# A change to a kernel

A Trainium2 kernel in raw Bass. Each change is traced through the code before it is run; then its result is given, and at the end why.

## The inputs

The reference program's inputs, by name, type and shape:

~~~text
x: float32 [8, 1024, 256]
adj: float32 [1024, 1024]
L0_gnn_weight: float32 [256, 256]
L0_gnn_bias: float32 [256]
L1_gnn_weight: float32 [256, 256]
L1_gnn_bias: float32 [256]
L2_gnn_w_qkv: float32 [256, 768]
L2_gnn_w_proj: float32 [256, 256]
L2_gnn_b_proj: float32 [256]
L2_gnn_ln_gamma: float32 [256]
L2_gnn_ln_beta: float32 [256]
L3_gnn_Wq: float32 [256, 256]
L3_gnn_bq: float32 [256]
L3_gnn_Wk: float32 [256, 256]
L3_gnn_bk: float32 [256]
L3_gnn_Wv: float32 [256, 256]
L3_gnn_bv: float32 [256]
L3_gnn_Wo: float32 [256, 256]
L3_gnn_bo: float32 [256]
~~~

## The kernel

This version passes the check below. Parts that the changes do not touch are left out, as marked.

~~~python
from contextlib import ExitStack
import concourse.bass as bass
from concourse import mybir
F32 = mybir.dt.float32
F32R = mybir.dt.float32r
ALU = mybir.AluOpType
ACT = mybir.ActivationFunctionType
AX_X = mybir.AxisListType.X
P = 128
EPS = 1e-5
HEADS = 8
BIG = 3.0e38
def wait_apart(eng, begun, sem, value):
    value = value if isinstance(value, int) else eng.to_reg(value)
    eng.wait_ge(begun, 1)
    eng.wait_ge(sem, value)
def make_identity(nc, pool, ident, made):
    nc.gpsimd.memset(ident[:], 0.0).then_inc(made, 1)
    pool.wait_ge(made, 1)
    nc.gpsimd.affine_select(out=ident[:], in_=ident[:], compare_op=ALU.not_equal, fill=1.0, base=0,
                            pattern=[[-1, P]], channel_multiplier=1).then_inc(made, 1)
def graph_phase(nc, a, x_mid, mask):
    B, N, D = a["x"].shape
    NT, DC = N // P, D // P
    HALF = N // 2
    HT = HALF // P
    SLOTS = 4
    ROUNDS = B // SLOTS
    YG = 2 * DC
    with ExitStack() as ctx:
        def sb(name, shape, dt=F32):
            return ctx.enter_context(nc.sbuf_tensor("g_" + name, shape, dt))
        def sem(name):
            return ctx.enter_context(nc.semaphore("g_" + name))
# ... lines 35 to 58 left out
        ps = [ctx.enter_context(nc.psum_tensor(f"g_ps{i}", [P, 512], F32)) for i in range(8)]
        y_ps, w_ps = ps[:4], ps[4:]
        made = sem("made")
        adj_in = [sem(f"adj_in{i}") for i in range(2)]
        w_in = sem("w_in")
# ... lines 64 to 86 left out
        AT = 2 * NT
        def job_of(m):
            return m % 4 // 2, 2 * (m // 4) + m % 2, m % 2
        def x_rows(dram, batch):
            return dram[batch].rearrange("(t p) d -> p t d", p=P)
        @block.sync
        def _(sp):
# ... lines 94 to 111 left out
        @block.tensor
        def _(pe):
            mm = nc.tensor.matmul
            pe.wait_ge(made, 2)
            for n in range(AT):
                m, nh = n % NT, n // NT
                pe.wait_ge(adj_in[nh], 16 * HT)
                if n >= 8:
                    pe.wait_ge(at_free, n - 7)
                for i in range(HT):
                    last = nc.tensor.transpose(ps[n % 8][:, i * P:(i + 1) * P],
                                               mask[:, nh * HT + i, m * P:(m + 1) * P], ident[:])
                last.then_inc(at_mm, 1)
            def split_product(out, stat, mov, first, final):
                (s_hi, s_lo), (m_hi, m_lo) = stat, mov
                mm(out, s_hi, m_hi, start=first, stop=False)
                mm(out, s_hi, m_lo, start=False, stop=False)
                return mm(out, s_lo, m_hi, start=False, stop=final)
            def y_group(job, g, s):
                nh, c = g // DC, g % DC
                pe.wait_ge(y_free, 4 * job + g + 1)
                for m in range(NT):
                    stat = (h_hi[s][:, m, c * P:(c + 1) * P], h_lo[s][:, m, c * P:(c + 1) * P])
                    mov = (adjT_hi[:, m, nh * HALF:(nh + 1) * HALF], adjT_lo[:, m, nh * HALF:(nh + 1) * HALF])
                    last = split_product(y_ps[g][:], stat, mov, m == 0, m == NT - 1)
                last.then_inc(y_mm, 1)
            def w_blocks(job, layer, qs):
                for q in qs:
                    pe.wait_ge(y_free, 4 * job + DC * (q // 2 + 1) + 4)
                    pe.wait_ge(w_free, 4 * job + q + 1)
                    for i in range(2):
                        t = 2 * q + i
                        for c in range(DC):
                            stat = (yT_hi[:, c, t * P:(t + 1) * P], yT_lo[:, c, t * P:(t + 1) * P])
                            mov = (w_hi[:, layer, c, :], w_lo[:, layer, c, :])
                            last = split_product(w_ps[q][:, i * D:(i + 1) * D], stat, mov, c == 0, c == DC - 1)
                    last.then_inc(w_mm, 1)
            pe.wait_ge(at_free, AT)
            pe.wait_ge(w_split, 1)
            with pe.Fori(0, ROUNDS) as rnd:
                for m in range(8):
                    job = 8 * rnd + m
                    layer, _, s = job_of(m)
                    pe.wait_ge(h_done, job + 1)
                    y_group(job, 0, s)
                    if m > 0:
# ... lines 158 to 180 left out
        @block.gpsimd
        def _(pool):
            make_identity(nc, pool, ident, made)
            nc.gpsimd.memset(half_neg[:], -0.5).then_inc(made, 1)
            pool.wait_ge(made, 3)
            chain = 0
            for job in range(8 * ROUNDS):
                layer, s, _ = job_of(job % 8)
                pool.wait_ge(mv_done, job + 1)
                nc.gpsimd.tensor_scalar(var_eps[:], mv[:, :, 1], EPS, None, ALU.add).then_inc(ln_chain, 1)
                pool.wait_ge(ln_chain, chain + 1)
                nc.gpsimd.tensor_tensor(rstd[:], var_eps[:], half_neg[:], op=ALU.pow).then_inc(ln_chain, 1)
                if layer:
                    pool.wait_ge(ln_chain, chain + 2)
                    nc.gpsimd.tensor_tensor(rstd[:], rstd[:], deg_is[:], op=ALU.mult).then_inc(ln_chain, 1)
                chain += 2 + layer
                if job == 1:
                    pool.wait_ge(deg_done, NT)
                    nc.gpsimd.tensor_scalar(deg_floor[:], deg[:], 1e-30, None, ALU.max).then_inc(r_chain, 1)
                    nc.gpsimd.tensor_scalar(deg_pos[:], deg[:], 0.0, None, ALU.is_gt).then_inc(r_chain, 1)
                    pool.wait_ge(r_chain, 2)
                    nc.gpsimd.tensor_tensor(deg_is[:], deg_floor[:], half_neg[:], op=ALU.pow).then_inc(r_chain, 1)
                    pool.wait_ge(r_chain, 3)
                    nc.gpsimd.tensor_tensor(deg_is[:], deg_is[:], deg_pos[:], op=ALU.mult).then_inc(r_chain, 1)
                    pool.wait_ge(r_chain, 4)
                pool.wait_ge(hn_done, job + 1)
                if job == 0:
                    pool.wait_ge(w_in, 64)
                nc.gpsimd.tensor_tensor(x_sb[s][:], x_sb[s][:],
                                        bias[:, layer:layer + 1, :].to_broadcast([P, NT, D]), op=ALU.add).then_inc(xb_done, 1)
        @block.vector
        def _(dve):
            def rstd_steps(job):
                return 2 * (job + 1) + 2 * (job // 4) + max(0, job % 4 - 1)
            def ln_stats(job):
                layer, s, _ = job_of(job % 8)
                if layer == 0:
                    dve.wait_ge(x_in[s], 16 * (job // 8 + 1))
                else:
                    dve.wait_ge(w_free, 4 * job)
                for t in range(NT):
                    nc.vector.bn_stats(stats[:, t, :], x_sb[s][:, t, :]).then_inc(stat_done, 1)
                dve.wait_ge(stat_done, 8 * job + 8)
                for t in range(NT):
                    last = nc.vector.bn_aggr(mv[:, t, :], stats[:, t, :])
                last.then_inc(mv_done, 1)
# ... lines 227 to 244 left out
            def y_lo(job, g):
                nh, c = g // DC, g % DC
                dve.wait_ge(y_hi_done, 4 * job + g + 1)
                cols = slice(nh * HALF, (nh + 1) * HALF)
                nc.vector.tensor_tensor(yT_lo[:, c, cols], y_ps[g][:], yT_hi[:, c, cols].bitcast(F32),
                                        op=ALU.subtract).then_inc(y_free, 1)
            def add_out(job, qs):
                layer, s, _ = job_of(job % 8)
                dve.wait_ge(xb_done, job + 1)
                for q in qs:
                    dve.wait_ge(w_mm, 4 * job + q + 1)
                    for i in range(2):
                        t = 2 * q + i
                        last = nc.vector.scalar_tensor_tensor(
                            out=x_sb[s][:, t, :], in0=w_ps[q][:, i * D:(i + 1) * D],
                            scalar=deg_is[:, t:t + 1] if layer else 1.0, in1=x_sb[s][:, t, :],
                            op0=ALU.mult, op1=ALU.add)
                    last.then_inc(w_free, 1)
# ... lines 263 to 272 left out
            for t in range(NT):
                nc.vector.memset(spare[:, t:t + 1], 0.0).then_inc(y_free if t < 4 else w_free, 1)
            jobs = 8 * ROUNDS
            for job in range(jobs):
# ... lines 277 to 294 left out
UNITS = 64
EARLY = [(5, ("norm", 3)), (6, ("turn", 0)), (8, ("out", 0)), (9, ("turn", 1)), (11, ("out", 1)),
         (12, ("turn", 2)), (14, ("out", 2)), (15, ("turn", 3)), (17, ("out", 3))]
MID = [(18, ("qk", 1, 0, 0)), (20, ("qk", 1, 1, 0)), (21, ("norm", 0)), (22, ("qk", 1, 0, 1)),
       (24, ("qk", 1, 1, 1)), (37, ("norm", 1)), (53, ("norm", 2))]
NEXT = [(38, ("h", 0, 0)), (39, ("h", 0, 1)), (40, ("h", 1, 0)), (41, ("h", 1, 1)),
        (43, ("v", 0)), (45, ("v", 1)), (46, ("v", 2)), (48, ("v", 3)),
        (50, ("qk", 0, 0, 0)), (51, ("qk", 0, 1, 0)), (54, ("qk", 0, 0, 1)), (55, ("qk", 0, 1, 1))]
PER_JOB = len(EARLY) + len(MID) + len(NEXT)
def blocks_of(first, core, more):
    table = sorted((EARLY if not first else []) + (MID if core else []) + (NEXT if more else []))
    skip = len(EARLY) if first else 0
    return {step: (skip + i, what) for i, (step, what) in enumerate(table)}
def attention_phase(nc, a, x_mid, x_mid2, out, mask):
    B, N, D = a["x"].shape
    NT, DC = N // P, D // P
    HD = D // HEADS
    HALF = N // 2
    HT = HALF // P
    JOBS = 2 * B
    SCALE = float(HD) ** -0.5
    GH = P // HD
    RING = 4
    XE = 3
    with ExitStack() as ctx:
        def sb(name, shape, dt=F32):
            return ctx.enter_context(nc.sbuf_tensor("t_" + name, shape, dt))
        def sem(name):
            return ctx.enter_context(nc.semaphore("t_" + name))
        def pb(name, width):
            return ctx.enter_context(nc.psum_tensor("t_" + name, [P, width], F32))
# ... lines 326 to 341 left out
        T = [sb(f"T{i}", [P, N]) for i in range(RING)]
        PT = [sb(f"PT{i}", [P, 4, NT, P]) for i in range(2)]
# ... lines 344 to 365 left out
        g_ps = pb("g_ps", 512)
        made = sem("made")
        raw_in = [sem(f"raw_in{i}") for i in range(2)]
        bias_in = sem("bias_in")
# ... lines 370 to 386 left out
        tr_done = [sem(f"tr_done{i}") for i in range(2)]
        pt_done = [sem(f"pt_done{i}") for i in range(2)]
        av_done = sem("av_done")
        ot_done = sem("ot_done")
        rinv_done = sem("rinv_done")
# ... lines 392 to 405 left out
        FIRST_BLOCKS = len(NEXT)
        def block_at(job, k):
            return PER_JOB * job + FIRST_BLOCKS - len(EARLY) + k
        def jobs(eng, body):
            body(0, 0, None, 0)
            with eng.Fori(1, B - 1) as job:
                body(job, 0, 0, 0)
            body(B - 1, 0, 0, 1)
            body(B, 1, 0, 1)
            with eng.Fori(B + 1, JOBS - 1) as job:
                body(job, 1, 1, 1)
            body(JOBS - 1, 1, 1, None)
        def tail_block(k):
            return block_at(JOBS, k) - len(NEXT)
        def x_of(layer, batch):
            return (x_mid, x_mid2)[layer][batch]
        @block.sync
        def _(sp):
# ... lines 424 to 437 left out
            def load_head(job, h, slot_free, staged):
                s, rows = h % 2, slice((h % GH) * HD, (h % GH + 1) * HD)
                if slot_free is not None:
                    wait_apart(sp, raw_in[0], s_done, slot_free)
                if staged is not None:
                    sp.wait_ge(g_free, staged)
                for part in range(4):
                    dst = slice(part * HD, (part + 1) * HD)
                    sp.dma_start(q4[s][dst, :].bitcast(F32), (st_hi, st_lo)[part // 2][0][rows, :].bitcast(F32)).then_inc(head_in[s], 16)
                    sp.dma_start(k4[s][dst, :].bitcast(F32), (st_hi, st_lo)[part % 2][1][rows, :].bitcast(F32)).then_inc(head_in[s], 16)
            def load_xe(job, layer, p):
                batch = job - B * layer
                sp.dma_start(xe[p % XE][:], x_of(layer, batch)[2 * p * P:2 * (p + 1) * P, :]
                             .rearrange("(t p) d -> p t d", p=P)).then_inc(xe_in[p], 16)
            def store(job, layer, p, n):
                batch = job - B * layer
                if layer == 0:
                    wait_apart(sp, raw_in[0], epi_done, 4 * job + p + 1)
                else:
                    wait_apart(sp, raw_in[0], g_free, n + 1)
                sp.dma_start((x_mid2, out)[layer][batch, 2 * p * P:2 * (p + 1) * P, :]
                             .rearrange("(t p) d -> p t d", p=P), xe[p % XE][:]).then_inc(x_stored, 16)
            def after_store(job, p):
                wait_apart(sp, raw_in[0], x_stored, 16 * (4 * job + p + 1))
            def body(job, layer, before, after):
                table = blocks_of(before is None, True, after is not None)
                at = {what: block_at(job, k) for k, what in table.values()}
                if before is not None:
                    for p in range(XE):
                        load_xe(job - 1, before, p)
                if after is not None:
                    wait_apart(sp, raw_in[0], v_moved, job + 1)
                    sp.dma_start(xa[:], x_of(after, job + 1 - B * after).rearrange("(t p) d -> p t d", p=P)).then_inc(xa_in, 16)
                load_head(job, 2, UNITS * job + 8, None)
                if before is not None:
                    store(job - 1, before, 0, at[("out", 0)])
                    after_store(job - 1, 0)
                    load_xe(job - 1, before, 3)
                load_head(job, 3, UNITS * job + 16, None)
                if before is not None:
                    store(job - 1, before, 1, at[("out", 1)])
                    store(job - 1, before, 2, at[("out", 2)])
                    store(job - 1, before, 3, at[("out", 3)])
                for h in range(4, HEADS):
                    load_head(job, h, UNITS * job + 8 * (h - 1), at[("qk", 1, 1, 1)] + 1 if h == 4 else None)
                if before is not None:
                    after_store(job - 1, 3)
                if after is not None:
                    load_head(job + 1, 0, UNITS * job + 56, at[("qk", 0, 1, 1)] + 1)
                    load_head(job + 1, 1, UNITS * job + 64, None)
            load_head(0, 0, None, FIRST_BLOCKS)
            load_head(0, 1, None, None)
            jobs(sp, body)
            table = blocks_of(False, False, False)
            at = {what: tail_block(k) for k, what in table.values()}
            for p in range(XE):
                load_xe(JOBS - 1, 1, p)
            for p in range(4):
                store(JOBS - 1, 1, p, at[("out", p)])
                if p == 0:
                    after_store(JOBS - 1, p)
                    load_xe(JOBS - 1, 1, XE)
            after_store(JOBS - 1, 3)
        @block.tensor
        def _(pe):
            mm = nc.tensor.matmul
            def split_product(dst, stat, mov, first, final):
                (s_hi, s_lo), (m_hi, m_lo) = stat, mov
                mm(dst, s_hi, m_hi, start=first, stop=False)
                mm(dst, s_hi, m_lo, start=False, stop=False)
                return mm(dst, s_lo, m_hi, start=False, stop=final)
            def scores(job, u, wait):
                job, u = (job + 1, u - UNITS) if u >= UNITS else (job, u)
                h, qt = u // NT, u % NT
                if qt == 0:
                    pe.wait_ge(head_in[h % 2], 128 * (4 * job + h // 2 + 1))
                if wait is not None:
                    pe.wait_ge(t_done, wait)
                for half in range(2):
                    cols = slice(half * HALF, (half + 1) * HALF)
                    last = mm(s_ps[u % 2][:, cols], q4[h % 2][:, qt * P:(qt + 1) * P], k4[h % 2][:, cols],
                              start=True, stop=True)
                last.then_inc(s_done, 1)
            def transposes(job, u):
                pe.wait_ge(p_done, UNITS * job + u + 1)
                for half in range(2):
                    pe.wait_ge(pt_done[half], UNITS * job + u + 1)
                    for i in range(HT):
                        kt = half * HT + i
                        last = nc.tensor.transpose(pt_ps[half][:, i * P:(i + 1) * P],
                                                   T[u % RING][:, kt * P:(kt + 1) * P], ident[:])
                    last.then_inc(tr_done[half], 1)
            def values(job, u):
                if u % 2 == 0:
                    return
                gr = u // 4 - 1 if u >= 4 else UNITS // 4 - 1
                h, col = gr // 2, gr % 4
                if u % 4 == 1:
                    pe.wait_ge(pt_done[0], UNITS * job + u)
                    pe.wait_ge(pt_done[1], UNITS * job + u)
                    if gr == UNITS // 8:
                        pe.wait_ge(v_moved, job + 1)
                    if col == 0:
                        pair_no = 4 * job + gr // 4 if u >= 4 else 4 * job - 1
                        if not (isinstance(job, int) and pair_no == 0):
                            pe.wait_ge(ot_done, pair_no)
                for kt in range(NT // 2 * (u % 4 // 2), NT // 2 * (u % 4 // 2 + 1)):
                    for j in range(4):
                        last = mm(ot_ps[j * HD:(j + 1) * HD, col * P:(col + 1) * P],
                                  v_sb[:, kt, h * HD:(h + 1) * HD], PT[gr % 2][:, j, kt, :],
                                  start=kt == 0, stop=kt == NT - 1)
                last.then_inc(av_done, 1)
            def one_block(n, what, layer, job_of_h):
                if not (isinstance(n, int) and n == 0):
                    pe.wait_ge(g_free, n)
                kind = what[0]
                if kind == "norm":
                    for i in range(4):
                        last = nc.tensor.transpose(g_ps[:, i * P:(i + 1) * P], ot_sb[:, i * P:(i + 1) * P], ident[:])
                elif kind == "turn":
                    for i in range(4):
                        t, c = 2 * what[1] + i // DC, i % DC
                        last = nc.tensor.transpose(g_ps[:, i * P:(i + 1) * P], o_sb[:, t, c * P:(c + 1) * P], ident[:])
                elif kind == "out":
                    for i in range(2):
                        for c in range(DC):
                            at = slice((DC * i + c) * P, (DC * i + c + 1) * P)
                            cols = slice(3 * D, 4 * D)
                            last = split_product(g_ps[:, i * D:(i + 1) * D], (oT_hi[:, at], oT_lo[:, at]),
                                                 (w_hi[layer][:, c, cols], w_lo[layer][:, c, cols]), c == 0, c == DC - 1)
                elif kind == "h":
                    c, nh = what[1:]
                    pe.wait_ge(hn_done, 8 * job_of_h + 4 * nh + 4)
                    for i in range(HT):
                        last = nc.tensor.transpose(g_ps[:, i * P:(i + 1) * P],
                                                   xa[:, nh * HT + i, c * P:(c + 1) * P], ident[:])
                elif kind == "qk":
                    g, w, nh = what[1:]
                    cols, toks = slice(w * D + g * P, w * D + (g + 1) * P), slice(nh * HALF, (nh + 1) * HALF)
                    for c in range(DC):
                        last = split_product(g_ps[:], (w_hi[layer][:, c, cols], w_lo[layer][:, c, cols]),
                                             (hT_hi[:, c, toks], hT_lo[:, c, toks]), c == 0, c == DC - 1)
                else:
                    cols = slice(2 * D, 3 * D)
                    for i in range(2):
                        toks = slice((2 * what[1] + i) * P, (2 * what[1] + i + 1) * P)
                        for c in range(DC):
                            last = split_product(g_ps[:, i * D:(i + 1) * D], (hT_hi[:, c, toks], hT_lo[:, c, toks]),
                                                 (w_hi[layer][:, c, cols], w_lo[layer][:, c, cols]), c == 0, c == DC - 1)
                last.then_inc(g_mm, 1)
            def body(job, layer, before, after):
                table = blocks_of(before is None, True, after is not None)
                for u in range(UNITS):
                    if u + 2 < UNITS or after is not None:
                        scores(job, u + 2, UNITS * job + u + 1)
                    if u in table:
                        k, what = table[u]
                        lay = before if (u, what) in EARLY else after if (u, what) in NEXT else layer
                        if what[0] == "norm":
                            pe.wait_ge(ot_done, 4 * job + what[1] + 1 if what[1] < 3 else 4 * job)
                        one_block(block_at(job, k), what, lay, job + 1)
                    transposes(job, u)
                    if u >= 4 or before is not None:
                        values(job, u)
            pe.wait_ge(made, 3)
            for n, (_, what) in enumerate(NEXT):
                if n == 4:
                    pe.wait_ge(w_split, 1)
                one_block(n, what, 0, 0)
            pe.wait_ge(w_split, 2)
            scores(0, 0, None)
            scores(0, 1, None)
            jobs(pe, body)
            for u in range(4):
                values(JOBS, u)
            for k, what in blocks_of(False, False, False).values():
                if what[0] == "norm":
                    pe.wait_ge(ot_done, 4 * JOBS)
                one_block(tail_block(k), what, 1, None)
        @block.scalar
        def _(act):
            copy = nc.scalar.activation
            def hi_part(n, what, layer, job):
                kind = what[0]
                if kind == "h":
                    c, nh = what[1:]
                    act.wait_ge(g_mm, n + 1)
                    copy(hT_hi[:, c, nh * HALF:(nh + 1) * HALF], g_ps[:], ACT.Relu).then_inc(h_hi_done, 1)
                elif kind == "qk":
                    g, w, nh = what[1:]
                    if not (g == 0 and isinstance(job, int) and job == 0):
                        for s in range(2):
                            act.wait_ge(head_in[s], 128 * (4 * job + 2 * g))
                    act.wait_ge(g_mm, n + 1)
                    copy(st_hi[w][:, nh * HALF:(nh + 1) * HALF], g_ps[:], ACT.Identity,
                         bias=b_qk[:, layer, w, g:g + 1]).then_inc(qk_hi_done, 1)
                elif kind == "turn":
                    act.wait_ge(g_mm, n + 1)
                    copy(oT_hi[:], g_ps[:], ACT.Copy).then_inc(oT_hi_done, 1)
            def exp(job, u):
                job, u = (job + 1, u - UNITS) if u >= UNITS else (job, u)
                act.wait_ge(t_done, UNITS * job + u + 1)
                nc.scalar.activation(T[u % RING][:], T[u % RING][:], ACT.Exp, bias=low[:, u % RING:u % RING + 1],
                                     scale=-1.0, accum_out=rsum[:, u:u + 1]).then_inc(p_done, 1)
            def copy_pt(job, u, half):
                act.wait_ge(tr_done[half], UNITS * job + u + 1)
                copy(PT[u // 4 % 2][:, u % 4, half * HT:(half + 1) * HT, :],
                     pt_ps[half][:].rearrange("p (k q) -> p k q", k=HT), ACT.Copy).then_inc(pt_done[half], 1)
            def copy_ot(after):
                act.wait_ge(av_done, after)
                copy(ot_sb[:], ot_ps[:], ACT.Copy).then_inc(ot_done, 1)
            def weights_hi(layer):
                act.wait_ge(raw_in[layer], (32, 64)[layer])
                raw = PT[layer][:].rearrange("p a b c -> p (a b c)")[:, 0:2 * 4 * D].rearrange("p (c o) -> p c o", c=DC)
                copy(w_hi[layer][:, :, 0:D], raw[:, :, 0:D], ACT.Copy, scale=-SCALE).then_inc(w_hi_done, 1)
                copy(w_hi[layer][:, :, D:], raw[:, :, D:], ACT.Copy).then_inc(w_hi_done, 1)
            weights_hi(0)
            act.wait_ge(bias_done, 2)
            for n, (_, what) in enumerate(NEXT):
                hi_part(n, what, 0, 0)
                if n == 3:
                    weights_hi(1)
            exp(0, 0)
            def body(job, layer, before, after):
                table = blocks_of(before is None, True, after is not None)
                for u in range(UNITS):
                    if u % 16 == 4 and (u >= 20 or before is not None):
                        copy_ot((UNITS * job + u - 4) // 2 if isinstance(job, int) else UNITS // 2 * job + (u - 4) // 2)
                    if u + 1 < UNITS or after is not None:
                        exp(job, u + 1)
                    if u in table:
                        k, what = table[u]
                        in_next = (u, what) in NEXT
                        hi_part(block_at(job, k), what, after if in_next else layer, job + 1 if in_next else job)
                    copy_pt(job, u, 0)
                    if u % 4 == 3:
                        copy_pt(job, u, 1)
            jobs(act, body)
            copy_ot(UNITS // 2 * JOBS)
            for k, what in blocks_of(False, False, False).values():
                hi_part(tail_block(k), what, 1, None)
        @block.vector
        def _(dve):
            def masked(job, u, layer):
                job, u = (job + 1, u - UNITS) if u >= UNITS else (job, u)
                qt = u % NT
                if layer == 1 and isinstance(job, int) and job == B:
                    dve.wait_ge(mask3_done, qt + 1)
                wait_apart(dve, made, s_done, UNITS * job + u + 1)
                nc.vector.tensor_tensor_reduce(out=T[u % RING][:], in0=s_ps[u % 2][:], in1=mask[:, qt, :],
                                               scale=1.0, scalar=3.4e38, op0=ALU.add, op1=ALU.min,
                                               accum_out=low[:, u % RING:u % RING + 1]).then_inc(t_done, 1)
            def finish_block(n, what, layer, job):
                kind = what[0]
                if kind == "h":
                    c, nh = what[1:]
                    cols = slice(nh * HALF, (nh + 1) * HALF)
                    dve.wait_ge(h_hi_done, 4 * job + 2 * c + nh + 1)
                    nc.vector.scalar_tensor_tensor(out=hT_lo[:, c, cols], in0=g_ps[:], scalar=0.0,
                                                   in1=hT_hi[:, c, cols].bitcast(F32),
                                                   op0=ALU.max, op1=ALU.subtract).then_inc(g_free, 1)
                elif kind == "qk":
                    g, w, nh = what[1:]
                    cols = slice(nh * HALF, (nh + 1) * HALF)
                    dve.wait_ge(qk_hi_done, 8 * job + 4 * g + 2 * nh + w + 1)
                    nc.vector.scalar_tensor_tensor(out=st_lo[w][:, cols], in0=g_ps[:], scalar=b_qk[:, layer, w, g:g + 1],
                                                   in1=st_hi[w][:, cols].bitcast(F32),
                                                   op0=ALU.add, op1=ALU.subtract).then_inc(g_free, 1)
                elif kind == "v":
                    tiles = slice(2 * what[1], 2 * what[1] + 2)
                    dve.wait_ge(g_mm, n + 1)
                    for g, dst in enumerate((v_sb, xa)):
                        src = g_ps[:].rearrange("p (t d) -> p t d", t=2)[:, :, g * P:(g + 1) * P]
                        if layer == 0:
                            last = nc.vector.tensor_copy(dst[:, tiles, 0:P], src)
                        else:
                            last = nc.vector.tensor_tensor(dst[:, tiles, 0:P], src,
                                                           b_v[:, :, g * P:(g + 1) * P].to_broadcast([P, 2, P]),
                                                           op=ALU.add)
                    last.then_inc(g_free, 1)
                elif kind == "norm":
                    pr = what[1]
                    cols = slice(16 * pr, 16 * pr + 16)
                    dve.wait_ge(g_mm, n + 1)
                    nc.vector.reciprocal(rinv[:, cols], rsum[:, cols]).then_inc(rinv_done, 1)
                    dve.wait_ge(rinv_done, 4 * job + pr + 1)
                    nc.vector.tensor_tensor(
                        o_sb[:, :, 2 * pr * HD:(2 * pr + 2) * HD].rearrange("p t (h d) -> p h t d", h=2),
                        g_ps[:].rearrange("p (h t d) -> p h t d", h=2, t=NT),
                        rinv[:, cols].rearrange("p (h t o) -> p h t o", h=2, o=1).to_broadcast([P, 2, NT, HD]),
                        op=ALU.mult).then_inc(g_free, 1)
                elif kind == "turn":
                    dve.wait_ge(oT_hi_done, 4 * job + what[1] + 1)
                    nc.vector.tensor_tensor(oT_lo[:], g_ps[:], oT_hi[:].bitcast(F32), op=ALU.subtract).then_inc(g_free, 1)
                elif layer == 0:
                    p = what[1]
                    b = p % 2
                    dve.wait_ge(g_mm, n + 1)
                    nc.vector.tensor_tensor(proj[b][:], g_ps[:].rearrange("p (t d) -> p t d", t=2),
                                            b_out[0][:].to_broadcast([P, 2, D]), op=ALU.add).then_inc(g_free, 1)
                    dve.wait_ge(g_free, n + 1)
                    for i in range(2):
                        nc.vector.bn_stats(stats2[b][:, i, :], proj[b][:, i, :]).then_inc(stat2_done, 1)
                    wait_apart(dve, made, stat2_done, 8 * job + 2 * p + 2)
                    for i in range(2):
                        last = nc.vector.bn_aggr(mv2[b][:, i, :], stats2[b][:, i, :])
                    last.then_inc(mv2_done, 1)
                else:
                    p = what[1]
                    dve.wait_ge(xe_biased, 4 * job + p + 1)
                    dve.wait_ge(g_mm, n + 1)
                    nc.vector.tensor_tensor(xe[p % XE][:], g_ps[:].rearrange("p (t d) -> p t d", t=2),
                                            xe[p % XE][:], op=ALU.add).then_inc(g_free, 1)
            def add_ln(job, p):
                b = p % 2
                dve.wait_ge(rstd2_done, 4 * job + p + 1)
                dve.wait_ge(proj_added, 4 * job + p + 1)
                for i in range(2):
                    nc.vector.scalar_tensor_tensor(out=proj[b][:, i, :], in0=proj[b][:, i, :], scalar=mv2[b][:, i, 0:1],
                                                   in1=gamma[:, 0, :], op0=ALU.subtract, op1=ALU.mult).then_inc(ln2_part, 1)
                dve.wait_ge(ln2_part, 8 * job + 2 * p + 2)
                for i in range(2):
                    last = nc.vector.scalar_tensor_tensor(out=xe[p % XE][:, i, :], in0=proj[b][:, i, :],
                                                          scalar=rstd2[b][:, i:i + 1], in1=xe[p % XE][:, i, :],
                                                          op0=ALU.mult, op1=ALU.add)
                last.then_inc(epi_done, 1)
            def copy_pt(job, u):
                dve.wait_ge(tr_done[1], UNITS * job + u + 1)
                nc.vector.tensor_copy(PT[u // 4 % 2][:, u % 4, HT:, :],
                                      pt_ps[1][:].rearrange("p (k q) -> p k q", k=HT)).then_inc(pt_done[1], 1)
            def ln_stats(job, t):
                if t == 0:
                    dve.wait_ge(xa_in, 16 * job + 16)
                nc.vector.bn_stats(stats[:, t, :], xa[:, t, :]).then_inc(stat_done, 1)
            def ln_mean(job):
                wait_apart(dve, made, stat_done, 8 * job + 8)
                for t in range(NT):
                    last = nc.vector.bn_aggr(mv[:, t, :], stats[:, t, :])
                last.then_inc(mv_done, 1)
            def norm(job, t):
                if t == 0:
                    wait_apart(dve, made, ln_chain, 2 * job + 2)
                nc.vector.tensor_scalar(xa[:, t, :], xa[:, t, :], mv[:, t, 0:1], rstd[:, t:t + 1],
                                        ALU.subtract, ALU.mult).then_inc(hn_done, 1)
            def weights_lo(layer):
                raw = PT[layer][:].rearrange("p a b c -> p (a b c)")[:, 0:2 * 4 * D].rearrange("p (c o) -> p c o", c=DC)
                dve.wait_ge(w_hi_done, 2 * layer + 2)
                nc.vector.scalar_tensor_tensor(out=w_lo[layer][:, :, 0:D], in0=raw[:, :, 0:D], scalar=-SCALE,
                                               in1=w_hi[layer][:, :, 0:D].bitcast(F32), op0=ALU.mult, op1=ALU.subtract)
                nc.vector.tensor_tensor(w_lo[layer][:, :, D:], raw[:, :, D:], w_hi[layer][:, :, D:].bitcast(F32),
                                        op=ALU.subtract).then_inc(w_split, 1)
            for t in range(NT):
                ln_stats(0, t)
            ln_mean(0)
            weights_lo(0)
            for t in range(NT):
                norm(0, t)
            dve.wait_ge(bias_done, 2)
            for n, (_, what) in enumerate(NEXT):
                finish_block(n, what, 0, 0)
                if n == 7:
                    weights_lo(1)
            for half in range(2):
                nc.vector.memset(spare[:, half:half + 1], 0.0).then_inc(pt_done[half], 1)
            masked(0, 0, 0)
            masked(0, 1, 0)
            def body(job, layer, before, after):
                table = blocks_of(before is None, True, after is not None)
                for u in range(UNITS):
                    if u + 2 < UNITS or after is not None:
                        masked(job, u + 2, layer if u + 2 < UNITS else after)
                    if u in table:
                        k, what = table[u]
                        early, in_next = (u, what) in EARLY, (u, what) in NEXT
                        finish_block(block_at(job, k), what, before if early else after if in_next else layer,
                                     job - 1 if early else job + 1 if in_next else job)
                    if u % 4 != 3:
                        copy_pt(job, u)
                    if before == 0 and (u - 2, ("out", (u - 10) // 3)) in EARLY:
                        add_ln(job - 1, (u - 10) // 3)
                    if after is not None:
                        if 25 <= u < 25 + NT:
                            ln_stats(job + 1, u - 25)
                        if u == 25 + NT:
                            ln_mean(job + 1)
                        if 34 <= u < 38:
                            norm(job + 1, 2 * (u - 34))
                            norm(job + 1, 2 * (u - 34) + 1)
            jobs(dve, body)
            for k, what in blocks_of(False, False, False).values():
                finish_block(tail_block(k), what, 1, JOBS - 1)
        @block.gpsimd
        def _(pool):
            make_identity(nc, pool, ident, made)
            nc.gpsimd.memset(half_neg[:], -0.5).then_inc(made, 1)
            nc.gpsimd.memset(b_qk[:, 0], 0.0).then_inc(bias_done, 1)
            pool.wait_ge(bias_in, 144)
            nc.gpsimd.tensor_scalar(b_qk[:, 1, 0, :], b_qk[:, 1, 0, :], -SCALE, None, ALU.mult).then_inc(bias_done, 1)
            pool.wait_ge(made, 3)
            def row_scale(job):
                wait_apart(pool, made, mv_done, job + 1)
                nc.gpsimd.tensor_scalar(var_eps[:], mv[:, :, 1], EPS, None, ALU.add).then_inc(ln_chain, 1)
                pool.wait_ge(ln_chain, 2 * job + 1)
                nc.gpsimd.tensor_tensor(rstd[:], var_eps[:], half_neg[:], op=ALU.pow).then_inc(ln_chain, 1)
            def move_v(job):
                wait_apart(pool, made, g_free, FIRST_BLOCKS if isinstance(job, int) and job == 0 else block_at(job, 0))
                if not (isinstance(job, int) and job == 0):
                    wait_apart(pool, made, av_done, UNITS // 2 * job)
                nc.gpsimd.tensor_copy(v_sb[:, :, P:2 * P], xa[:, :, 0:P]).then_inc(v_moved, 1)
            def bias_xe(job, layer, p):
                pool.wait_ge(xe_in[p], 16 * (job + 1))
                nc.gpsimd.tensor_tensor(xe[p % XE][:], xe[p % XE][:], (beta, b_out[1])[layer][:].to_broadcast([P, 2, D]),
                                        op=ALU.add).then_inc(xe_biased, 1)
            def add_proj(job, p):
                b = p % 2
                wait_apart(pool, made, mv2_done, 4 * job + p + 1)
                nc.gpsimd.tensor_scalar(var2[:], mv2[b][:, :, 1], EPS, None, ALU.add).then_inc(var2_done, 1)
                pool.wait_ge(var2_done, 4 * job + p + 1)
                nc.gpsimd.tensor_tensor(rstd2[b][:], var2[:], half_neg[:, 0:2], op=ALU.pow).then_inc(rstd2_done, 1)
                pool.wait_ge(xe_biased, 4 * job + p + 1)
                nc.gpsimd.tensor_tensor(xe[p % XE][:], xe[p % XE][:], proj[b][:], op=ALU.add).then_inc(proj_added, 1)
            def epilogue(job, layer):
                for p in range(XE):
                    bias_xe(job, layer, p)
                for p in range(4):
                    if layer == 0:
                        add_proj(job, p)
                    if p == 0:
                        bias_xe(job, layer, XE)
            def mask3():
                for t in range(NT):
                    pool.wait_ge(t_done, UNITS * (B - 1) + UNITS - NT + t + 1)
                    pool.dma_start(mask[:, t, :], a["adj"][t * P:(t + 1) * P, :]).then_inc(mask_in[t], 16)
                for t in range(NT):
                    pool.wait_ge(mask_in[t], 16)
                    nc.gpsimd.tensor_scalar(mask[:, t, :], mask[:, t, :], 1.0, -1.0e9, ALU.subtract, ALU.mult)\
                        .then_inc(mask3_done, 1)
            row_scale(0)
            def body(job, layer, before, after):
                move_v(job)
                if before is not None:
                    epilogue(job - 1, before)
                if after is not None:
                    row_scale(job + 1)
                if layer != after and after is not None:
                    mask3()
            jobs(pool, body)
            epilogue(JOBS - 1, 1)
def build_program(nc, a, out):
    N = a["adj"].shape[0]
    B, _, D = a["x"].shape
    x_mid = nc.dram_tensor("x_after_graph_layers", (B, N, D), F32, kind="Internal").ap()
    x_mid2 = nc.dram_tensor("x_after_layer_2", (B, N, D), F32, kind="Internal").ap()
    with nc.sbuf_tensor("mask", [P, N // P, N], F32) as mask:
        graph_phase(nc, a, x_mid, mask)
        attention_phase(nc, a, x_mid, x_mid2, out, mask)
_INS = ["x", "adj", "L0_gnn_weight", "L0_gnn_bias", "L1_gnn_weight", "L1_gnn_bias", "L2_gnn_w_qkv",
        "L2_gnn_w_proj", "L2_gnn_b_proj", "L2_gnn_ln_gamma", "L2_gnn_ln_beta", "L3_gnn_Wq", "L3_gnn_bq",
        "L3_gnn_Wk", "L3_gnn_bk", "L3_gnn_Wv", "L3_gnn_bv", "L3_gnn_Wo", "L3_gnn_bo"]
def kernel(**inputs):
    import numpy as _np
    import concourse.bacc as _bacc
    from concourse import mybir as _mybir
    from concourse.bass_utils import run_bass_kernel_spmd as _run
    nc = _bacc.Bacc("TRN2", target_bir_lowering=False, num_devices=1)
    arrays, aps = {}, {}
    for name in _INS:
        arr = _np.ascontiguousarray(inputs[name])
        arrays["in_" + name] = arr
        aps[name] = nc.dram_tensor("in_" + name, arr.shape, _mybir.dt.from_np(arr.dtype), kind="ExternalInput").ap()
    out = nc.dram_tensor("out", inputs["x"].shape, _mybir.dt.float32, kind="ExternalOutput").ap()
    build_program(nc, aps, out)
    r = _run(nc, [arrays], core_ids=[0])
    return r.results[0]["out"]
~~~

## The check

Each version is built for the chip and then run in the instruction-level simulator with its race detector on. The run must end, and the outputs must be finite and agree with the reference within bounds. A version can fail by a data race, a semaphore race, a deadlock, NaN or inf, wrong values, a read of memory that it has not written, or a refusal by the build. The simulator fills memory that was never written with NaN and refuses most reads of bytes that still belong to an earlier tile.

## Change 1, to the kernel above

~~~diff
--- before.py
+++ after.py
@@ -528,11 +528,9 @@
                                                    T[u % RING][:, kt * P:(kt + 1) * P], ident[:])
                     last.then_inc(tr_done[half], 1)
             def values(job, u):
-                if u % 2 == 0:
-                    return
                 gr = u // 4 - 1 if u >= 4 else UNITS // 4 - 1
                 h, col = gr // 2, gr % 4
-                if u % 4 == 1:
+                if u % 4 == 0:
                     pe.wait_ge(pt_done[0], UNITS * job + u)
                     pe.wait_ge(pt_done[1], UNITS * job + u)
                     if gr == UNITS // 8:
@@ -541,7 +539,7 @@
                         pair_no = 4 * job + gr // 4 if u >= 4 else 4 * job - 1
                         if not (isinstance(job, int) and pair_no == 0):
                             pe.wait_ge(ot_done, pair_no)
-                for kt in range(NT // 2 * (u % 4 // 2), NT // 2 * (u % 4 // 2 + 1)):
+                for kt in range(2 * (u % 4), 2 * (u % 4) + 2):
                     for j in range(4):
                         last = mm(ot_ps[j * HD:(j + 1) * HD, col * P:(col + 1) * P],
                                   v_sb[:, kt, h * HD:(h + 1) * HD], PT[gr % 2][:, j, kt, :],
@@ -662,7 +660,7 @@
                 table = blocks_of(before is None, True, after is not None)
                 for u in range(UNITS):
                     if u % 16 == 4 and (u >= 20 or before is not None):
-                        copy_ot((UNITS * job + u - 4) // 2 if isinstance(job, int) else UNITS // 2 * job + (u - 4) // 2)
+                        copy_ot(UNITS * job + u - 4)
                     if u + 1 < UNITS or after is not None:
                         exp(job, u + 1)
                     if u in table:
@@ -673,7 +671,7 @@
                     if u % 4 == 3:
                         copy_pt(job, u, 1)
             jobs(act, body)
-            copy_ot(UNITS // 2 * JOBS)
+            copy_ot(UNITS * JOBS)
             for k, what in blocks_of(False, False, False).values():
                 hi_part(tail_block(k), what, 1, None)
         @block.vector
@@ -842,7 +840,7 @@
             def move_v(job):
                 wait_apart(pool, made, g_free, FIRST_BLOCKS if isinstance(job, int) and job == 0 else block_at(job, 0))
                 if not (isinstance(job, int) and job == 0):
-                    wait_apart(pool, made, av_done, UNITS // 2 * job)
+                    wait_apart(pool, made, av_done, UNITS * job)
                 nc.gpsimd.tensor_copy(v_sb[:, :, P:2 * P], xa[:, :, 0:P]).then_inc(v_moved, 1)
             def bias_xe(job, layer, p):
                 pool.wait_ge(xe_in[p], 16 * (job + 1))
~~~

### Trace

1. The diff, hunk by hunk.
- `values`, first hunk: the early return on even `u` goes; the waits on `pt_done`, `v_moved`, `ot_done` move from `u % 4 == 1` to `u % 4 == 0`.
- `values`, second hunk: the `kt` range becomes two values per call, in place of four per odd call; it touches `ot_ps`, `v_sb`, `PT[gr % 2]`, `av_done`.
- Scalar body: `copy_ot` waits `av_done` for `UNITS * job + u - 4`.
- Scalar tail: `copy_ot(UNITS * JOBS)`.
- `move_v`: `av_done` threshold `UNITS * job`.

2. Coverage of `kt`. The old code at u%4=1 took `range(0, 4)` and at 3 `range(4, 8)`, with NT = 8 (UNITS = 64 = 8 heads × NT). The new code takes 0-1, 2-3, 4-5, 6-7 at u%4 = 0..3. `start` falls at kt 0 and `stop` at kt 7, once each. The matmuls of one column group stay in the same order; the `j` order within `kt` is unchanged.

3. `av_done` counts. Each call now increments once. In job 0, `before` is None, so calls run for u = 4..63: 60. Job 1 adds u = 0..3, which belong to gr 15 of job 0, giving 64, then 60 more. After the call at (job, u), the count is 64·job + u − 3. Before the call at u it is 64·job + u − 4.
Scalar `copy_ot` at u = 20 in job 0 waits 16: groups 0..3 used u = 4..19, 16 calls. At job 1, u = 4 it waits 64: exactly job 0's groups. The tail's four `values(JOBS, u)` bring the count to 64·JOBS. `move_v(job)` waits 64·job, which is all of job−1's groups. All agree.

4. Is the register form sound? `UNITS * job + u - 4` with a Fori register is a bass expression like `UNITS * job + u + 1` used elsewhere. For `isinstance(job, int)` it gives the same value, so dropping the branch is harmless. At job register and u = 4 it is 64·job + 0.

5. Does the PE wait for `pt_done` one unit earlier deadlock? At u = 4: `pt_done[0] >= 64·job + 4`, after `transposes(job, 4)`. `pt_done` starts with a memset increment on each half: value 1 before any copy. Copy of unit v makes it v + 2. So value u means copies through u − 2 are done; at u = 4 that is unit 2 only. The group gr 0 reads `PT[0]` units 0..3, so unit 3 is needed: value 5.
The old code at u = 5 waited `64·job + 5`, meaning units through 3: enough. Now `u` is 4, and 4 leaves unit 3's copy unproved.

6. Does another wait cover it? `transposes(job, 4)`, issued just before `values(job, 4)`, does `pe.wait_ge(pt_done[half], UNITS * job + u + 1)` for both halves: value 5 at u = 4. That is copies through unit 3, both halves. PE executes waits in order, so when `values(job, 4)` issues, both halves have reached 5. The explicit waits are redundant there.
The semaphore values are met by different engines: `pt_done[1]` comes from Vector for u%4 != 3 and Scalar for 3. Each copy awaits `tr_done[1]` of its unit, and that transpose awaited the previous copy, so increments are serial.
In the tail no `transposes` precede: `values(JOBS, 0)` waits `pt_done >= 64·JOBS`, with the explicit wait now at u = 0. The value 64·JOBS means copies through unit 64·JOBS − 2. The last unit, 63 of the final job, is not covered.

7. The old tail: at u = 1 it waited 64·JOBS + 1, all 64·JOBS copies plus memset. Now both halves wait only 64·JOBS. What orders the last copy otherwise? The preceding PE instructions are `transposes(JOBS-1, 63)`, whose waits are `pt_done >= 64·JOBS` (u + 1 = 64), and then `values(JOBS-1, 63)` of gr 14. Then `values(JOBS, 0)` has gr 15, `PT[1]`, j = 0..3, kt 0 and 1. The j = 3 moving operand is `PT[1][:, 3, 0, :]`, written by Scalar's `copy_pt(JOBS-1, 63, 0)`.
The `ot_done` wait applies only when col == 0; gr 15 gives col 3. The `v_moved` wait is only for gr 8. No wait in `values(JOBS, 1..3)` either. So nothing makes PE wait for unit 63's copies, in either half.

8. Timing in that run: the transposes of unit 63 finish, `tr_done` rises, and Scalar and PE proceed together. PE first runs `values(JOBS-1, 63)`: 8 matmuls, then the tail matmuls. Scalar's half 0 copy, then half 1 copy, both run in that window. The read at kt 0, j = 3 races the write regardless of who wins; the race detector sees no edge.

9. Other places. Inside a job the boundary u = 0 with `before` follows `transposes(job, 0)`, whose wait 64·job + 1 covers it. PT reuse: gr's last read is at u%4 = 3 as before, ahead of the next `transposes`, whose `tr_done` gates the copy into that buffer. `ot_ps` rewriting waits `ot_done` at col 0, now at u = 4 mod 16; Scalar issues that `copy_ot` at the same u, waiting only on calls through u − 1, so no cycle. `ot_done >= 4·job + gr // 4` is reached there.

10. Weighing: counts, thresholds and steady state close. The tail's unordered read of `PT[1]` unit 63 against Scalar's copy is present on every schedule. Stale finite data would give wrong values afterwards, but the race is met first. The forecast is a data race.

Verdict before the run: it fails with a data race (chance of passing: 6 in 100).

### Result

The version failed with a data race.

~~~text
RaceCondition: Single-core race (core 0)
READ(t_PT1) without proper synchronization with prior op WRITE(t_PT1) which is Activation instruction #2711, but this READ is only synchronized with Activation instructions through #2710.
Prior Instruction I-16509 : ACT Activation wait:S[t_tr_done0]>=1024 out=[dt.float32@t_PT1_set+3072:[[4096, 128], [1, 512]]] in=[dt.float32@t_pt_ps0_set:[[512, 128], [1, 512]], 0, 1, 0] func=ActivationFunctionType.Copy  update:S[t_pt_done0]++1
Current Instruction I-13976 :  PE Matmult out=[dt.float32@t_ot_ps_set+49536:[[512, 32], [1, 128]]] in=[dt.float32@t_PT1_set+3072:[[4096, 128], [1, 128]], dt.float32@t_v_set+224:[[2048, 128], [1, 32]]] start_tensor_calc=True stop_tensor_calc=False tile_size=(128, 32) tile_position=(0, 96) 
~~~

## Trying a fix

Step 7 found this: the READ is the tail's `j` 3, `kt` 0 matmul on `t_PT1_set+3072`, the WRITE Activation #2711, unit 63's half 0 copy. Both `pt_done` waits must count one more, covering every caller of `values`; no other threshold slipped.

~~~diff
--- before.py
+++ after.py
@@ -532,6 +532,6 @@
                 h, col = gr // 2, gr % 4
                 if u % 4 == 0:
-                    pe.wait_ge(pt_done[0], UNITS * job + u)
-                    pe.wait_ge(pt_done[1], UNITS * job + u)
+                    pe.wait_ge(pt_done[0], UNITS * job + u + 1)
+                    pe.wait_ge(pt_done[1], UNITS * job + u + 1)
                     if gr == UNITS // 8:
                         pe.wait_ge(v_moved, job + 1)
~~~

In the tail both waits become 1025: the memset plus all 1024 copies, so unit 63 is ordered in each half. Inside a job, `transposes(job, u)` has already waited for the same value, so no new block arises there. The copies of unit 63 need only `tr_done`, raised before the tail, so no cycle forms. The `av_done` counts close as traced; the remaining risk is a fault hidden by this race. Chance of passing: 94 in 100.

The patched version passed the check.

The run confirms that the last copy of each half now precedes the tail's reads, and that no other fault was hidden; the patched version was not run on a chip. The patch cures the fault and keeps the whole change. In the tail `kt` 0 to 3 read half 0 alone, yet wait for half 1 too, as they did before the change. No other printed place needs mending.

## Why change 1 failed

A wait orders a read only after the increments that it counts, and the memset's increment takes one of them, so the tail's 1024 counted only 1023 copies. Before the change the tail waited at `u = 1`, where the same expression counted the last copy.

A chip could be harmed: the Trainium skill (Trainium Architecture) says engines synchronise only through semaphores, so PE could read group 13's old probabilities.

The trace in hindsight. The forecast was right, by the right cause. Steps 6 and 7 decided it, and both hold: the tail has no transposes in front of it to cover the lowered wait. The result bears out the Scalar half 0 write and the `j` = 3, `kt` = 0 read that step 7 named. The patched version's pass agrees with steps 3 and 9, that the `av_done` and `ot_done` counts close. No step rested on left-out lines.

To carry over. When a wait whose threshold contains the loop index moves to an earlier index, recompute its value against the semaphore's initial increments, and check the epilogue call, where a neighbouring wait that covered it in the loop may be missing.
